# A change to a kernel

A Trainium2 kernel in Tile. Each change is traced through the code before it is run; then its result is given, and at the end why.

## The inputs

From the reference program:

~~~python
kernel_name = 'mk_adaln_d1_jaxref_r4_bd4b18'
~~~

The reference program's inputs, by name, type and shape:

~~~text
L0_attn_x: float32 [8, 1024, 256]
L0_attn_A: float32 [256, 256]
L0_attn_B: float32 [256, 256]
L0_attn_C: float32 [256, 256]
L0_attn_gamma: float32 [256]
L0_attn_beta: float32 [256]
L0_ffn_wf: float32 [256, 256]
L0_ffn_uf: float32 [256, 256]
L0_ffn_bf: float32 [256]
L0_ffn_wi: float32 [256, 256]
L0_ffn_ui: float32 [256, 256]
L0_ffn_bi: float32 [256]
L0_ffn_wc: float32 [256, 256]
L0_ffn_uc: float32 [256, 256]
L0_ffn_bc: float32 [256]
L0_ffn_wo: float32 [256, 256]
L0_ffn_uo: float32 [256, 256]
L0_ffn_bo: float32 [256]
L0_ffn_in_c: float32 [256]
L0_c: float32 [8, 256]
L0_wmod: float32 [256, 1536]
~~~

## The kernel

This version passes the check below. Parts that the changes do not touch are left out, as marked.

~~~python
from collections import deque
from contextlib import ExitStack
import concourse.bass as bass
import concourse.tile as tile
from concourse import mybir
from concourse.masks import make_identity
from concourse._compat import with_exitstack
F32 = mybir.dt.float32
I32 = mybir.dt.int32
AF = mybir.ActivationFunctionType
ALU = mybir.AluOpType
AX = mybir.AxisListType
PSUM = bass.MemoryType.PSUM
DRAM = bass.MemoryType.DRAM
P = 128
NB = 8
S = 1024
D = 256
KC = D // P
J = 16
L = S // J
WARM = 52
UNIT = 8
GROUP = 16
NGROUP = L // GROUP
TOL = 2.0 ** -20
EPS = 1e-5
IDLE = 3
FLOOR = 0.25
W32 = 32
Q = P // W32
@with_exitstack
def adaln_kernel(
    ctx: ExitStack,
    tc: tile.TileContext,
    x: bass.AP,
# ... lines 37 to 50 left out
    wo: bass.AP,
    uo: bass.AP,
    bo: bass.AP,
    in_c: bass.AP,
    c: bass.AP,
    wmod: bass.AP,
    out: bass.AP,
):
    nc = tc.nc
    ctx.enter_context(tc.manual_schedule())
    const = ctx.enter_context(tc.tile_pool(name="const", bufs=1))
    big = ctx.enter_context(tc.tile_pool(name="big", bufs=1))
    ld = ctx.enter_context(tc.tile_pool(name="ld", bufs=6))
    late = ctx.enter_context(tc.tile_pool(name="late", bufs=1))
    gates_p = ctx.enter_context(tc.tile_pool(name="gates_p", bufs=5))
    cpool = ctx.enter_context(tc.tile_pool(name="cpool", bufs=2))
    small = ctx.enter_context(tc.tile_pool(name="small", bufs=3))
    dram = ctx.enter_context(tc.tile_pool(name="dram", bufs=1, space=DRAM))
    psum = ctx.enter_context(tc.tile_pool(name="psum", bufs=1, space=PSUM))
    rings = {"rec": deque(["r0", "r1"]), "mm": deque(["m0", "m1", "m2"]), "gate": deque(["y0", "y1", "y2"])}
    def shaped(t, shape):
        n = 1
        for v in shape[1:]:
            n *= v
        t = t[: shape[0], :n]
        return t.rearrange("p (a b) -> p a b", a=shape[1]) if len(shape) == 3 else t
    def bank_at(place, shape, name):
        return shaped(psum.tile([P, 512], F32, tag=place, name=name), shape)
    def bank(shape, name, tag="mm"):
        ring = rings[tag]
        ring.rotate(-1)
        return bank_at(ring[-1], shape, name)
    def rec_bank(wide=False):
        return bank([P, KC, NB * J], "rec", "mm" if wide else "rec")
    def load_tile(name):
        return ld.tile([P, 2, D], F32, tag="ld", name=name)
    T = big.tile([P, KC, NB, L * J], F32, name="T")
    H = big.tile([P, KC, NB, L * J], F32, name="H")
    E = big.tile([P, KC, NB, J + 1], F32, name="E")
    def at_step(s):
        return slice(s * J, (s + 1) * J)
    idle = gates_p.tile([P, 2, D], F32, tag="gate", name="idle")
    nc.vector.memset(idle[:, 0, :], 0.0)
    idle_ps = bank([P, D], "idle_ps", "rec")
    def idle_mm():
        nc.tensor.matmul(idle_ps, idle[:, 0, :P], idle[:, 0, :], start=True, stop=True)
    for _ in range(IDLE):
        idle_mm()
    ident = const.tile([P, P], F32, name="ident")
    make_identity(nc, ident)
    mhalf = const.tile([P, 4], F32, name="mhalf")
    nc.gpsimd.memset(mhalf, -0.5)
    ones = const.tile([P, 1], F32, name="ones")
    nc.gpsimd.memset(ones, 1.0)
    nc.gpsimd.memset(E, 0.0)
    wT = {n: const.tile([P, KC, D], F32, name=f"{n}T") for n in
          ("A", "B", "C", "wf", "uf", "wi", "ui", "wc", "uc", "wo", "uo")}
    bias = {n: const.tile([P, KC], F32, name=f"{n}_col") for n in ("bf", "bi", "bc", "in_c")}
    first = {n: const.tile([P, KC], F32, name=f"{n}_first") for n in ("bf", "bi", "bc")}
    bo_bc = const.tile([P, D], F32, name="bo_bc")
    mods = const.tile([P, 4, NB], F32, name="mods")
    spare = const.tile([P, 6, 4, D], F32, name="spare")
    scT = const.tile([P, KC, NB], F32, name="scT")
    scR = const.tile([P, KC, P], F32, name="scR")
    rows = dram.tile([NB, 3, D], F32, name="rows")
    h1_rows = dram.tile([NB, S, D], F32, name="h1_rows")
    h2_rows = dram.tile([NGROUP * NB, Q, P, 2 * D // Q], F32, name="h2_rows")
    def unit_rows(t, b, u):
        rows = t[b].rearrange("(j s) d -> j s d", j=J)[:, u * UNIT : (u + 1) * UNIT]
        return rows if u >= 2 * (NGROUP - 1) else rows.rearrange("j s d -> s j d")
    def by_step(t):
        return t.rearrange("b (j s) d -> (b j) s d", j=J)
    def x_place(u):
        spots = {2: (0, 2), 3: (0, 3), 4: (1, 3)}
        if u == 0:
            return [gates_p.tile([P, 2, D], F32, tag="gate", name="x0") for _ in range(4)]
        if u == 1:
            return [cpool.tile([P, 2, D], F32, tag="c", name="x1") for _ in range(2)]
        if u in spots:
            k, pair = spots[u]
            t = H[:, k, :, pair * 2 * P : (pair + 1) * 2 * P]
        else:
            return [spare[:, 2 * (u - 5) + i] for i in range(2)]
        return [t[:, :4, :], t[:, 4:, :]]
    flat = spare[:, :3].rearrange("p u r d -> p (u r d)").rearrange("p (n m) -> p n m", m=P)
    sums = {n: flat[:, 4 * i : 4 * i + 4, :] for i, n in enumerate(("wi", "ui", "wc", "uc", "wf", "uf"))}
    h_sums = [spare[:, 3, 2 * i : 2 * i + 2, :].rearrange("p r (b m) -> p (r b) m", b=2) for i in range(2)]
    c_sums = spare[:, 4, 0:2, :].rearrange("p r (b m) -> p (r b) m", b=2)
    gb_rows = [spare[:, 4, 2 + i, :] for i in range(2)]
    ga_rows = [spare[:, 5, 2 * i : 2 * i + 2, :] for i in range(2)]
    def load_mod(col, queue):
        w = load_tile(f"wm_{col}")
        queue.dma_start(w, wmod[:, col * D : (col + 1) * D].rearrange("(k p) j -> p k j", p=P))
        return w
    def load_weight(src, name, queue):
        w = load_tile(f"{name}_nat")
        queue.dma_start(w, src.rearrange("(o p) i -> p o i", p=P))
        return w
    def silu_c():
        pair = load_tile("c_sb")
        c_sb, sig = pair[:NB, 0, :], pair[:NB, 1, :]
        nc.scalar.dma_start(c_sb, c)
        return c_sb, sig
    def silu_t(c_sb, sig):
        nc.scalar.activation(sig, c_sb, AF.Sigmoid)
        nc.vector.tensor_tensor(sig, c_sb, sig, ALU.mult)
        ps = bank([P, KC, NB], "scT_ps")
        for k in range(KC):
            nc.tensor.transpose(ps[:, k, :], sig[:, k * P : (k + 1) * P], ident[:NB, :NB])
        idle_mm()
        nc.vector.tensor_copy(
            scR.rearrange("p k (b j) -> p k b j", b=NB),
            ps.unsqueeze(3).to_broadcast([P, KC, NB, J]),
        )
        nc.scalar.copy(scT, ps)
    def mod_rows(w, i):
        ps = bank([P, D], f"row_ps_{i}", "gate")
        for k in range(KC):
            nc.tensor.matmul(ps, scR[:, k, :], w[:, k, :], start=(k == 0), stop=(k == KC - 1))
        if i == 0:
            nc.scalar.copy(row_mod[:, 0, :], ps)
        else:
            nc.scalar.add(row_mod[:, 1, :], ps, 1.0)
    def mod_cols(w, i, j0):
        ps = bank([P, 2, NB], f"mod_ps_{i}", "gate")
        for o in range(KC):
# ... lines 177 to 181 left out
            if o == KC - 1:
# ... lines 183 to 185 left out
                else:
                    nc.scalar.add(dst, ps, 1.0)
            yield 4
    def gate_rows(wa, wb, gm):
        ps = bank([NB, 2, D], "gate_ps", "rec")
        for g, w in enumerate((wa, wb)):
            for k in range(KC):
                nc.tensor.matmul(
                    ps[:, g, :], scT[:, k, :], w[:, k, :], start=(k == 0), stop=(k == KC - 1)
                )
        sgn, mag = load_tile("sgn")[:NB, :, :], load_tile("mag")[:NB, :, :]
        nc.vector.tensor_scalar(sgn, ps, 0.0, 2.0, ALU.is_ge, ALU.mult)
        nc.vector.tensor_scalar(sgn, sgn, -1.0, None, ALU.add)
# ... lines 199 to 207 left out
    def weight_sums(name):
        w, z = wT[name], sums[name]
        a11, a21, a12, a22 = (w[:, k, m * P : (m + 1) * P] for k in range(KC) for m in range(2))
        for dst, a, b, op in ((z[:, 0, :], a21, a22, ALU.add), (z[:, 1, :], z[:, 0, :], a11, ALU.subtract),
                              (z[:, 2, :], a11, a21, ALU.subtract), (z[:, 3, :], a12, z[:, 1, :], ALU.subtract)):
            nc.gpsimd.tensor_tensor(dst, a, b, op)
    def token_sums(engine, dst, v):
        engine.tensor_tensor(
            dst[:, 0:2, :], v[:, :, P:], v[:, 0, :].rearrange("p (n c) -> p n c", n=2), ALU.subtract
        )
        engine.tensor_tensor(dst[:, 2, :], v[:, 1, P:], dst[:, 0, :], ALU.subtract)
        engine.tensor_tensor(dst[:, 3, :], v[:, 1, :P], dst[:, 2, :], ALU.subtract)
    def transposed(name, w, tag, copy=None):
        ps = bank([P, KC, D], f"{name}_ps", tag)
        for k in range(KC):
            for o in range(KC):
                nc.tensor.transpose(
                    ps[:, k, o * P : (o + 1) * P], w[:, o, k * P : (k + 1) * P], ident
                )
            if k == KC - 1:
                (copy or nc.scalar.copy)(wT[name], ps)
            yield 2
    def whole(parts):
        for _ in parts:
            pass
# ... lines 233 to 247 left out
    def stats(dst, src, tag):
        st = small.tile([P, 6], F32, tag=f"st{tag}", name=f"st{tag}")
        nc.vector.bn_stats(st, src)
        nc.vector.bn_aggr(dst, st)
    def rstd_of(mv, n, tag):
        v = small.tile([P, n], F32, tag=f"v{tag}", name=f"v{tag}")
        nc.vector.tensor_scalar(v, mv[:, :, 1], EPS, None, ALU.add)
        r = small.tile([P, n], F32, tag=f"r{tag}", name=f"r{tag}", bufs=6)
        nc.gpsimd.tensor_tensor(r, v, mhalf[:, :n], ALU.pow)
        return r
    class FirstNorm:
        def __init__(self, keep=False):
            self.keep, self.tiles, self.ends, self.known, self.tp = keep, [], {}, {}, {}
        def load(self, s0, t):
            n = t.shape[1]
            nc.sync.dma_start(t, by_step(x)[:, s0 : s0 + n, :])
            self.tiles += [(s0 + q, t[:, q, :]) for q in range(n)]
            if self.keep:
                self.ends[s0 + n - 1] = (s0, t)
        def load_unit(self, u, parts=None):
            for i, t in enumerate(x_place(u)):
                if parts is None or i in parts:
                    self.load(u * UNIT + i * t.shape[1], t)
        def measure(self, i):
            if i >= len(self.tiles):
                return
            n = 2 if i < UNIT else 4
            if i % n == 0:
                self.mv = small.tile([P, 4, 2], F32, tag="mv1", name="mv1", bufs=6)[:, :n, :]
            stats(self.mv[:, i % n, :], self.tiles[i][1], "1")
            if i % n == n - 1:
                r = rstd_of(self.mv, n, "1")
                for q in range(n):
                    self.known[i - i % n + q] = (self.mv[:, q, 0:1], r[:, q : q + 1])
        def shift(self, i):
            if i >= len(self.tiles):
                return
            row, (m, r) = self.tiles[i][1], self.known.pop(i)
            nc.vector.scalar_tensor_tensor(
                row, row, m, row_mod[:, 1, :], ALU.subtract, ALU.mult
            )
            nc.vector.scalar_tensor_tensor(row, row, r, row_mod[:, 0, :], ALU.mult, ALU.add)
            if self.tiles[i][0] in self.ends:
                s0, t = self.ends[self.tiles[i][0]]
                nc.sync.dma_start(by_step(h1_rows)[:, s0 : s0 + t.shape[1], :], t)
        def turn(self, i):
            if i >= len(self.tiles):
                return
            tp = self.tp[i] = bank([P, KC, P], "tp1", "gate")
            for k in range(KC):
                nc.tensor.transpose(
                    tp[:, k, :], self.tiles[i][1][:, k * P : (k + 1) * P], ident
                )
        def place(self, i):
            if i in self.tp:
                nc.scalar.copy(T[:, :, :, at_step(self.tiles[i][0])], split(self.tp.pop(i)))
    def seed_b(s, wide=False):
        ps = rec_bank(wide)
        for k in range(KC):
            for m in range(KC):
                nc.tensor.matmul(
                    ps[:, m, :], wT["B"][:, k, m * P : (m + 1) * P], T[:, k, :, at_step(s)],
                    start=(k == 0 and m == 0), stop=False, skip_group_check=True,
                )
        return ps
    def seed_h(s):
        ps = rec_bank()
        nc.scalar.copy(split(ps), H[:, :, :, at_step(s)])
        return ps
    def split(ps):
        return ps.rearrange("p k (b j) -> p k b j", b=NB)
    def keep_b(ps, s):
        nc.scalar.copy(H[:, :, :, at_step(s)], split(ps))
    def add_a(ps, src):
        for k in range(KC):
            for m in range(KC):
                nc.tensor.matmul(
                    ps[:, m, :], wT["A"][:, k, m * P : (m + 1) * P], src[:, k, :, :],
                    start=False, stop=(k == KC - 1), skip_group_check=True,
                )
    starts, ends = E[:, :, :, 0:J], E[:, :, :, 1 : J + 1]
    class Sweep:
        def __init__(self, keep, direct=0):
            self.keep, self.direct, self.src, self.ps = keep, direct, starts, {}
            self.single = False
        def seed(self, s):
            if s < L and s not in self.ps:
                self.ps[s] = seed_b(s) if s < self.direct else seed_h(s)
        def step(self, s):
            ps = self.ps.pop(s)
            add_a(ps, self.src)
            if not self.single:
                self.seed(s + 1)
            if self.keep:
                dst = H[:, :, :, at_step(s)]
            elif s == L - 1:
                dst = ends
            else:
                dst = split(load_tile("h")[:, :, : NB * J])
            nc.scalar.activation(dst, split(ps), AF.Tanh)
            if self.single:
                self.seed(s + 1)
            self.src = dst
        def one_bank(self):
            self.single = True
            ring = rings["rec"]
            return ring.popleft()
    class Behind:
        def __init__(self):
            self.xt, self.py, self.r3, self.po, self.o = {}, {}, {}, {}, {}
            self.ct, self.ut, self.h1, self.turned, self.mv = {}, {}, {}, {}, {}
            self.act, self.half, self.gb, self.ga = {}, {}, {}, {}
            self.banks, self.late_act, self.y = {}, {}, {}
        def take_banks(self, other=None):
            self.other = other
            free = ["m0", "m1", "m2", other if other is not None else rings["rec"][-1]]
            self.banks = dict(zip(("py", "x2", "x1", "po"), free))
        def hand_back(self):
            return self.other
        def at(self, i):
            g, b = divmod(i, NB)
            return g, b, slice(g * 2 * P, (g + 1) * 2 * P)
        def load(self, i, halves=(0, 1), pool=None):
            g, b, _ = self.at(i)
            for name, to, src in (("xt", self.xt, x), ("h1", self.h1, h1_rows)):
                if i not in to:
                    if pool is None:
                        to[i] = load_tile(name)
                    else:
                        to[i] = pool.tile([P, 2, D], F32, tag="gate", name=name)
                for q in halves:
                    nc.sync.dma_start(to[i][:, q, :], unit_rows(src, b, 2 * g + q))
        def load_ga(self, i, place=None):
            g, b, _ = self.at(i)
            self.ga[i] = ga_rows[i % 2] if place is None else place
            nc.sync.dma_start(
                self.ga[i].rearrange("p a d -> p (a d)"),
                rows[b, 0:2, :].rearrange("a d -> (a d)").partition_broadcast(P),
            )
        def load_gb(self, i):
            g, b, _ = self.at(i)
            self.gb[i] = gb_rows[i % 2]
            nc.sync.dma_start(self.gb[i], rows[b, 2, :].partition_broadcast(P))
        def add_beta(self, i):
            g, b, _ = self.at(i)
            nc.gpsimd.tensor_tensor(
                self.xt[i], self.xt[i],
                self.ga[i][:, 1, :].unsqueeze(1).to_broadcast([P, 2, D]), ALU.add,
            )
        def reorder(self, i):
            g, b, cols = self.at(i)
            if g < NGROUP - 1:
                return
            for k in range(KC):
                nc.gpsimd.tensor_copy(
                    T[:, k, b, cols].rearrange("p (q j s) -> p q j s", q=2, j=J),
                    H[:, k, b, cols].rearrange("p (q s j) -> p q j s", q=2, j=J),
                )
        def project_seed(self, i):
            self.py[i, (0, 1)] = py = bank_at(self.banks["py"], [P, 2, D], "py")
            nc.scalar.copy(py, self.h1[i])
        def project(self, i, halves=(0, 1)):
            g, b, _ = self.at(i)
            h = T if g == NGROUP - 1 else H
            shape = [P, len(halves), D]
            seeded = (i, halves) in self.py
            if not seeded:
                self.py[i, halves] = (
                    bank_at(self.banks["py"], shape, "py") if self.banks else bank(shape, "py")
                )
            py = self.py[i, halves]
            for n, q in enumerate(halves):
                cq = slice((2 * g + q) * P, (2 * g + q + 1) * P)
                for k in range(KC):
                    nc.tensor.matmul(
                        py[:, n, :], h[:, k, b, cq], wT["C"][:, k, :],
                        start=(not seeded and n == 0 and k == 0), stop=(k == KC - 1),
                        skip_group_check=True,
                    )
                yield
            if not seeded:
                h1 = self.h1[i]
                nc.vector.tensor_tensor(
                    py, py, h1[:, halves[0] : halves[0] + len(halves), :], ALU.add
                )
        def norm_b(self, i, halves=(0, 1)):
            py, n = self.py.pop((i, halves)), len(halves)
            g, b, cols = self.at(i)
            mv = small.tile([P, 2, 2], F32, tag="mv2", name="mv2")[:, :n, :]
            for m in range(n):
                stats(mv[:, m, :], py[:, m, :], "2")
            self.half[i] = rstd_of(mv, n, "2")
            yield
            for m, q in enumerate(halves):
                nc.vector.scalar_tensor_tensor(
                    T[:, q, b, cols], py[:, m, :], mv[:, m, 0:1], self.ga[i][:, 0, :],
                    ALU.subtract, ALU.mult,
                )
        def norm_c(self, i, halves=(0, 1)):
            g, b, cols = self.at(i)
            n, xt, r = len(halves), self.xt[i], self.half.pop(i)
            places = [xt[:, q, :] if halves == (0,) else H[:, q, b, cols] for q in halves]
            for m, q in enumerate(halves):
                nc.vector.scalar_tensor_tensor(
                    places[m], T[:, q, b, cols], r[:, m : m + 1], xt[:, q, :], ALU.mult, ALU.add
                )
            yield
            mv3 = self.mv[i] = small.tile([P, 2, 2], F32, tag="mv3", name="mv3")[:, :n, :]
            for m, row in enumerate(places):
                stats(mv3[:, m, :], row, "3")
            self.half[i] = rstd_of(mv3, n, "3")
        def norm_d(self, i, halves=(0, 1)):
            n, mv3, r3 = len(halves), self.mv.pop(i), self.half.pop(i)
            nmr = small.tile([P, 2], F32, tag="nmr", name="nmr", bufs=6)[:, :n]
            nc.vector.scalar_tensor_tensor(nmr, mv3[:, :, 0], -1.0, r3, ALU.mult, ALU.mult)
            for m, q in enumerate(halves):
                self.r3[i, q] = (nmr[:, m : m + 1], r3[:, m : m + 1])
        def norms(self, i, halves=(0, 1)):
            whole(self.norm_b(i, halves))
            whole(self.norm_c(i, halves))
            self.norm_d(i, halves)
        def second_rows(self, i):
            g, b, cols = self.at(i)
            row = gates_p.tile([P, 2 * D], F32, tag="gate", name="row")
            for q in range(2):
                nmr, r3 = self.r3.pop((i, q))
                nc.scalar.activation(
                    row.rearrange("p (a q k f) -> p q k a f", a=Q, q=2, k=KC)[:, q],
                    H[:, q, b, cols].rearrange("p (k a f) -> p k a f", k=KC, a=Q),
                    AF.Identity, bias=nmr, scale=r3,
                )
            nc.sync.dma_start(
                h2_rows[i].rearrange("a p e -> p a e"), row.rearrange("p (a e) -> p a e", a=Q)
            )
        def near_rows(self, i):
            g, b, cols = self.at(i)
            for q in range(2):
                nmr, r3 = self.r3.pop((i, q))
                nc.scalar.activation(
                    T[:, q, b, cols], H[:, q, b, cols], AF.Identity, bias=nmr, scale=r3
                )
        def near(self, i):
            g, b, cols = self.at(i)
            tp = bank([P, KC, 2 * P], "tp2")
            for q in range(2):
                for k in range(KC):
                    nc.tensor.transpose(
                        tp[:, k, q * P : (q + 1) * P],
                        T[:, q, b, g * 2 * P + k * P : g * 2 * P + (k + 1) * P], ident,
                    )
            self.turned[i] = tp
            for k in range(KC):
                self.second(i, k)
        def second_back(self, i):
            g, b, cols = self.at(i)
            nc.sync.dma_start(
                T[:, :, b, cols],
                h2_rows[i].rearrange("a (m t) e -> (a m) (t e)", t=Q)
                .rearrange("p (c e) -> p c e", c=KC),
            )
        def second_turn(self, i, k):
            g, b, cols = self.at(i)
            if k == 0:
                self.turned[i] = gates_p.tile([P, KC, 2 * P], F32, tag="gate", name="turned")
            pieces = T[:, :, b, cols].rearrange("p c (t q k f) -> p k c t q f", t=2, q=2, k=KC)
            nc.vector.transpose(
                self.turned[i][:, k, :].rearrange("p (q m c t) -> p c t q m", q=2, m=W32, c=2),
                pieces[:, k],
            )
        def second(self, i, k):
            g, b, cols = self.at(i)
            nc.scalar.activation(
                T[:, k, b, cols], self.turned[i][:, k, :], AF.Identity,
                bias=mods[:, k, b : b + 1], scale=mods[:, 2 + k, b : b + 1],
            )
        def h_sum(self, i):
            g, b, cols = self.at(i)
            token_sums(nc.gpsimd, h_sums[i % 2], T[:, :, b, cols])
        names = (("wi", "ui", "bi", AF.Sigmoid), ("wc", "uc", "bc", AF.Tanh),
                 ("wf", "uf", "bf", AF.Sigmoid))
        def results(self, i):
            if i not in self.y:
                a, b, c = (bank_at(f"y{n}", [P, 2, 2 * P], f"y{n}") for n in range(3))
                self.y[i] = [(a[:, 0, :], b[:, 0, :]), (a[:, 1, :], b[:, 1, :]), (c[:, 0, :], c[:, 1, :])]
                self.whole_y = a, b, c
            return self.y[i]
        def gates_x(self, i, which):
            g, b, cols = self.at(i)
            y = self.results(i)
            for m in range(KC):
                for q in which:
                    for k in range(KC):
                        nc.tensor.matmul(
                            y[q][m], wT[self.names[q][0]][:, k, m * P : (m + 1) * P],
                            T[:, k, b, cols], start=(q == 0 or q == 2 and m == 0) and k == 0,
                            stop=(k == KC - 1), skip_group_check=True,
                        )
        M1, M2, M3, M4, M5, M6, M7 = (0, 0), (2, 2), (7, 3), (3, 7), (4, 4), (5, 6), (6, 5)
        def operand(self, i, state):
            g, b, cols = self.at(i)
            v = self.ct[g] if state else T[:, :, b, cols]
            z = c_sums if state else h_sums[i % 2]
            return [v[:, k, n * P : (n + 1) * P] for k in range(KC) for n in range(2)] + [
                z[:, n, :] for n in range(4)
            ]
        def product(self, i, n, state, which, dst, fresh=False):
            name = self.names[n][1 if state else 0]
            w, z = wT[name], sums[name]
            blocks = [w[:, k, m * P : (m + 1) * P] for k in range(KC) for m in range(2)] + [
                z[:, m, :] for m in range(4)
            ]
            nc.tensor.matmul(
                dst, blocks[which[0]], self.operand(i, state)[which[1]],
                start=fresh, stop=True, skip_group_check=True,
            )
        def gates(self, i):
# ... lines 564 to 571 left out
            ya, yb, yc = (t.rearrange("p n (r c) -> p n r c", r=2) for t in self.whole_y)
            def put(gates, state, which, place):
                for n in gates:
                    if place < 2:
                        dst = x_of[n][:, place, :]
                        self.product(i, n, state, which, dst, fresh=n // 2 not in begun)
                        begun.add(n // 2)
                    else:
                        m, half = divmod(place - 2, 2)
                        dst = y[n][m][:, half * P : (half + 1) * P]
                        self.product(i, n, state, which, dst)
            def both(gates, which, place):
                for state in parts:
                    put(gates, state, which, place)
            late_act = self.late_act[i] = gates_p.tile([P, KC, 2 * P], F32, tag="gate", name="act")
            kept = late_act.rearrange("p k (n c) -> p (k n) c", n=2)
            def views(gates, m, half):
                if len(gates) == 2:
                    return x2, (ya, yb)[m][:, :, half, :], kept[:, 0:2, :]
                return x1, yc[:, m : m + 1, half, :], kept[:, 2:3, :]
            def copy(gates, m):
                xs, block, twice = views(gates, m, 0)
                nc.scalar.copy(block, xs[:, :, 0, :])
                if m == 0:
                    nc.scalar.copy(twice, xs[:, :, 1, :])
            def add(gates, m):
                xs, block, twice = views(gates, m, 1)
                nc.vector.tensor_tensor(block, xs[:, :, 0, :], twice, ALU.add)
            for state in parts:
                for which, place in ((self.M1, 0), (self.M5, 1)):
                    for gates in (duo_, one):
                        put(gates, state, which, place)
            copy(duo_, 0)
            copy(one, 0)
# ... lines 606 to 609 left out
            yield "sums"
            add(duo_, 0)
            yield "sums"
            add(one, 0)
            both(duo_, self.M7, 0)
            both(one, self.M7, 0)
# ... lines 616 to 619 left out
            yield "last sums"
            add(duo_, 1)
            add(one, 1)
            yield "last"
            both(duo_, self.M4, 4)
            both(one, self.M3, 3)
            both(one, self.M4, 4)
        def gate_acts(self, i):
# ... lines 628 to 630 left out
            for n in range(3):
                if n == 2 and i in self.late_act:
                    act.append(self.late_act.pop(i))
                else:
                    act.append(gates_p.tile([P, KC, 2 * P], F32, tag="gate", name="act"))
# ... lines 636 to 643 left out
        def state(self, i):
            g, b, cols = self.at(i)
            ai, ag, af = self.act.pop(i)
            if b == 0:
                ct = self.ct[g] = cpool.tile([P, KC, 2 * P], F32, tag="c", name="ct")
                for m in range(KC):
                    nc.vector.scalar_tensor_tensor(
                        ct[:, m, :], af[:, m, :], bias["in_c"][:, m : m + 1], ai[:, m, :],
                        ALU.mult, ALU.add,
                    )
            else:
                ct = self.ct[g]
                nc.vector.tensor_tensor(af, af, ct, ALU.mult)
                nc.vector.tensor_tensor(ct, af, ai, ALU.add)
            if b < NB - 1:
                token_sums(nc.vector, c_sums, ct)
        def last_c(self, g, where):
            ct = self.ct.pop(g)
            pu = bank_at(where, [P, 2, D], "pu")
            for q in range(2):
                for k in range(KC):
                    nc.tensor.matmul(
                        pu[:, q, :], ct[:, k, q * P : (q + 1) * P], wT["uo"][:, k, :],
                        start=(q == 0 and k == 0), stop=(k == KC - 1), skip_group_check=True,
                    )
            ut = self.ut[g] = late.tile([P, 2, D], F32, tag="ut", name="ut")
            nc.vector.tensor_tensor(ut, pu, bo_bc.unsqueeze(1).to_broadcast([P, 2, D]), ALU.add)
        def out_mm(self, i, where=None, split=None):
            g, b, cols = self.at(i)
            po = self.po.setdefault(i, [])
            for q in range(2):
                cq = slice((2 * g + q) * P, (2 * g + q + 1) * P)
                if split is not None:
                    po.append(bank_at(split[q], [P, 2, D], "po"))
                elif where is not None:
                    po.append(po[0] if q else bank_at(where, [P, 2, D], "po"))
                for k in range(KC):
                    nc.tensor.matmul(
                        po[q][:, q, :], T[:, k, b, cq], wT["wo"][:, k, :],
                        start=(split is not None or where is not None) and k == 0,
                        stop=(k == KC - 1), skip_group_check=True,
                    )
                yield
        def out_seed(self, i):
            po = bank_at(self.banks["po"], [P, 2, D], "po")
            self.po[i] = [po, po]
            nc.scalar.copy(po, self.ut[i // NB])
        def out_tanh(self, i):
            o = self.o[i] = load_tile("o")
            nc.scalar.activation(o, self.po.pop(i)[0], AF.Tanh)
        def out_mul(self, i):
            o = self.o[i]
            row = self.gb.pop(i).unsqueeze(1).to_broadcast([P, 2, D])
            nc.vector.tensor_tensor(o, o, row, ALU.mult)
        def out_end(self, i):
            g, b, cols = self.at(i)
            nc.gpsimd.tensor_tensor(H[:, :, b, cols], H[:, :, b, cols], self.o.pop(i), ALU.add)
            for q in range(2):
                self.store(i, q, nc.sync)
        def store(self, i, q, queue):
            g, b, cols = self.at(i)
            queue.dma_start(unit_rows(out, b, 2 * g + q), H[:, q, b, cols])
        gb_all = T[:, 0, :, 0:D]
        def load_gb_all(self):
            for b in range(NB):
                nc.sync.dma_start(self.gb_all[:, b, :], rows[b, 2, :].partition_broadcast(P))
        def last_add(self, i, q=slice(0, 2)):
            part = self.po[i][q.start][:, q, :]
            nc.vector.tensor_tensor(part, part, self.ut[self.at(i)[0]][:, q, :], ALU.add)
            nc.scalar.activation(part, part, AF.Tanh)
        def last_mul(self, i):
            g, b, cols = self.at(i)
            po, row = self.po.pop(i), self.gb_all[:, b, :].unsqueeze(1)
            if i < NGROUP * NB - 1:
                o = load_tile("o")
                nc.vector.tensor_tensor(o, po[0], row.to_broadcast([P, 2, D]), ALU.mult)
                nc.gpsimd.tensor_tensor(H[:, :, b, cols], H[:, :, b, cols], o, ALU.add)
                self.store(i, 0, nc.sync)
                return
            halves = [(po[q][:, q, :], H[:, q, b, cols]) for q in range(2)]
            o = load_tile("o")
            nc.vector.tensor_tensor(o[:, 0, :], halves[0][0], row[:, 0, :], ALU.mult)
            nc.gpsimd.tensor_tensor(halves[0][1], halves[0][1], o[:, 0, :], ALU.add)
            self.store(i, 0, nc.sync)
            nc.vector.tensor_tensor(halves[1][0], halves[1][0], row[:, 0, :], ALU.mult)
            nc.vector.tensor_tensor(halves[1][1], halves[1][1], halves[1][0], ALU.add)
            self.store(i, 1, nc.scalar)
        def finish(self, i0, ready):
            n = NGROUP * NB
            b = self.banks
            places = deque([rings["rec"][0], b["py"]] + ["y0", "y1", "y2"] + [b["po"]])
            for i in range(i0 + 1, n - 1):
                whole(self.out_mm(i, places.popleft()))
            for i in range(i0, n + 1):
# ... lines 738 to 748 left out
                if i == n - 1:
                    self.last_add(i, slice(1, 2))
                    self.store(i - 2, 1, nc.scalar)
                    self.store(i - 1, 1, nc.sync)
        def run(self, sweep=None, make=None, compare=None, ready=lambda: None):
            n = NGROUP * NB
            lag = 3
            steps = deque(range(GROUP, L)) if sweep is not None else ()
            checks = []
            def step():
                if steps:
                    s = steps.popleft()
                    sweep.step(s)
                    if s == L - 1:
                        checks.append(compare())
            def have(i):
                return 0 <= i < n
            def whole_norms(i):
                whole(self.project(i, (1,)))
                g, b, cols = self.at(i)
                nc.gpsimd.tensor_copy(H[:, 0, b, cols], self.xt[i][:, 0, :])
                self.norms(i, (1,))
            def fill():
                for i in range(2):
                    step()
                    whole_norms(i)
                self.load(3)
                step()
                make(8)
                step()
                self.near_rows(0)
                make(8)
                step()
                self.near(0)
                whole(self.project(2))
                self.norms(2)
                self.load_ga(3)
                make(99)
                weight_sums("uf")
                self.gates_x(0, (0,))
                step()
                self.near_rows(1)
                self.gates_x(0, (1,))
                step()
                self.near(1)
                self.gates_x(0, (2,))
                self.add_beta(3)
                self.h_sum(1)
                step()
            def steps_of(t):
                if t < NB + lag:
                    return 3
                return 3 if t % NB == lag else 1
            if sweep is None:
                self.take_banks()
                self.load_ga(0)
                self.load(0)
                self.add_beta(0)
            else:
                fill()
                late_w = [(nm, load_weight(w, nm, nc.sync)) for nm, w in (("wo", wo), ("uo", uo))]
                self.take_banks(sweep.one_bank())
                rings["late"] = deque([self.banks["x2"], self.banks["x1"]])
            for t in range(0 if sweep is None else lag, n + lag):
                j, o = t - lag, t - lag - NB
                later, cur, far, turn = (have(i) for i in (t + 1, t, t - 1, t - 2))
                norm, first_slot = far, sweep is not None and t == lag
                if first_slot:
                    norm = turn = False
                if sweep is None and j == 0:
                    self.gates_x(0, (0, 1, 2))
                gates = self.gates(j) if j > 0 else iter(())
                project = self.project(t) if cur else iter(())
                places = {0: "", 1: "a", 2: "ad", 3: "abd", 4: "abcd"}[steps_of(t) if steps else 0]
                norm_b = self.norm_b(t - 1) if norm else iter(())
                norm_c = self.norm_c(t - 1) if norm else iter(())
                def step_at(place):
                    if place in places:
                        step()
                if later:
                    self.load(t + 1)
                outs = iter(())
                if have(o):
                    self.load_gb(o)
                    self.out_seed(o)
                    outs = self.out_mm(o)
                if t == 3 * NB:
                    self.load_gb_all()
                if j == 0:
                    self.gate_acts(j)
                    self.state(j)
                next(gates, None)
                if first_slot:
                    for nm, w in late_w:
                        whole(transposed(nm, w, "late"))
                        next(project)
                        step_at("ab"[nm == "uo"])
                elif j == 0:
                    pass
                else:
                    step_at("a")
                if not places:
                    next(outs, None)
                next(norm_b, None)
                next(norm_b, None)
                if cur and (t > lag or sweep is None and t > 0):
                    self.project_seed(t)
                if later:
                    self.load_ga(t + 1)
                if have(o - 1):
                    self.out_mul(o - 1)
                    self.out_end(o - 1)
                next(gates, None)
                if j % NB == 0:
                    if j > 0:
                        step_at("b")
                    next(gates, None)
                next(norm_c, None)
                if later:
                    self.add_beta(t + 1)
                    self.reorder(t + 1)
                if j % NB != 0:
                    next(gates, None)
                if turn:
                    self.second_turn(t - 2, 0)
                next(gates, None)
                if turn:
                    self.second_turn(t - 2, 1)
                    for k in range(KC):
                        self.second(t - 2, k)
                    self.h_sum(t - 2)
                next(gates, None)
                next(norm_c, None)
                if norm:
# ... lines 883 to 895 left out
                if far:
                    self.second_rows(t - 1)
                    self.second_back(t - 1)
                if have(o):
                    self.out_tanh(o)
                step_at("d")
                if j == n - 1:
                    whole(self.out_mm(o + 1, self.banks["x2"]))
                if have(j) and j % NB == NB - 1:
                    self.last_c(j // NB, self.banks["x1"] if j == n - 1 else self.banks["po"])
                if j == n - 1:
# ... lines 907 to 911 left out
    xs = [gates_p.tile([P, 2, D], F32, tag="gate", name="xs") for _ in range(2)]
    wm = {1: load_mod(1, nc.sync), 0: load_mod(0, nc.scalar)}
    norm.load(L - WARM, xs[0])
    nat = {"B": load_weight(B, "B", nc.sync)}
    norm.load(L - WARM + 2, xs[1])
    nat["A"] = load_weight(A, "A", nc.sync)
    nat["C"] = load_weight(C, "C", nc.sync)
    for half, more in enumerate(((("wi", wi), ("wc", wc)), (("wf", wf), ("ui", ui), ("uc", uc)))):
        norm.load_unit(2, (half,))
        for n, w in more:
            nat[n] = load_weight(w, n, nc.sync)
    for u in range(3, UNIT):
        norm.load_unit(u)
    silu_t(c_sb, sig)
    row_mod = late.tile([P, 2, D], F32, tag="ut", name="row_mod")
    def between(*names):
        for n in names:
            whole(transposed(n, nat[n], "rec"))
# ... lines 930 to 935 left out
    for i in range(2):
        norm.shift(i)
        norm.turn(i)
        if i == 0:
            between("C")
        norm.place(i)
    def gate_tables():
        wa, wb = load_mod(2, nc.sync), load_mod(5, nc.sync)
        gm = load_tile("gm")[:NB, :, :]
        nc.sync.dma_start(gm[:, 0, :], gamma.partition_broadcast(NB))
        nc.sync.dma_start(gm[:, 1, :], beta.partition_broadcast(NB))
        nc.sync.dma_start(bo_bc, bo.partition_broadcast(P))
        for n, v in (("bf", bf), ("bi", bi), ("bc", bc), ("in_c", in_c)):
            nc.sync.dma_start(bias[n], v.rearrange("(k p) -> p k", p=P))
        yield
        yield
        for _ in gate_rows(wa, wb, gm):
            yield
    def weights():
        todo = [("uf", uf), (3, None), (4, None), (None, None)]
        ahead = deque()
        def fetch():
            while todo and len(ahead) < 4:
                n, w = todo.pop(0)
                if n is None:
                    ahead.append((n, None))
                elif w is None:
                    ahead.append((n, load_mod(n, nc.sync)))
                else:
                    ahead.append((n, load_weight(w, n, nc.sync)))
        fetch()
        yield 0
        while ahead:
            n, w = ahead.popleft()
            if n is None:
                parts = first_bias()
            elif n in (3, 4):
# ... lines 973 to 977 left out
    def make(records):
        while records > 0:
            n = next(made, None)
            if n is None:
                return
            records -= n
    tables, made = gate_tables(), weights()
    def ahead(i):
        norm.shift(i + 4)
        norm.measure(i + 8)
    ps = {}
    for i in range(2):
# ... lines 990 to 994 left out
        if i == 1:
            norm.place(2)
        keep_b(ps[s], s)
        between(*(("wi", "wc"), ("wf", "ui", "uc"))[i])
# ... lines 999 to 1004 left out
    for s in range(L - WARM, L):
# ... lines 1006 to 1014 left out
        norm.turn(m + 3)
        norm.place(m + 3)
        ahead(m)
        if s + 2 < L:
# ... lines 1019 to 1024 left out
    for _ in tables:
        pass
    behind = Behind()
    for s in range(GROUP):
        sweep.step(s)
        norm.turn(WARM + 3 + s)
        norm.place(WARM + 3 + s)
        ahead(WARM + s)
        if s == 0:
            next(made)
        if s == 6:
            for i in range(3):
                behind.load_ga(i, spare[:, 3, 0:2, :] if i == 2 else None)
        if 1 <= s <= 5:
            weight_sums(("wi", "ui", "wc", "uc", "wf")[s - 1])
        if s == 5:
            for i in range(2):
                behind.load(i, (0,), gates_p)
        if s == UNIT:
            for i in range(2):
                behind.load(i, (1,))
            behind.add_beta(0)
            behind.load(2)
        if s in (10, 12):
            i = (s - 10) // 2
            whole(behind.project(i, (0,)))
            behind.norms(i, (0,))
            behind.add_beta(i + 1)
        elif s > 10:
            make(8 if s > 11 else 4)
    flag = const.tile([1, 1], I32, name="flag")
    def compare():
        diff, near = load_tile("diff"), load_tile("near")
        diff, near = (
            t.rearrange("p k d -> p (k d)")[:, : KC * NB * J].rearrange("p (a j) -> p a j", j=J)
            for t in (diff, near)
        )
        nc.vector.tensor_tensor(
            diff, H[:, :, :, at_step(L - 1)].rearrange("p k b j -> p (k b) j"),
            E[:, :, :, 1:].rearrange("p k b j -> p (k b) j"), ALU.subtract,
        )
        nc.vector.tensor_scalar(near, diff, TOL, None, ALU.is_le)
        nc.vector.scalar_tensor_tensor(near, diff, -TOL, near, ALU.is_ge, ALU.mult)
        count = small.tile([P, 1], F32, tag="count", name="count")
        nc.vector.tensor_reduce(count, near, AX.XY, ALU.add)
        yield
        total = bank_at(behind.banks["x1"], [1, 1], "total")
        nc.tensor.matmul(total, count, ones, start=True, stop=True)
        nc.vector.tensor_scalar(flag, total, float(P * KC * NB * J), None, ALU.not_equal)
    again = []
    def ready():
        again.append(nc.values_load(flag[0:1, 0:1], min_val=0, max_val=1))
        engines = [mybir.EngineType[n] for n in ("PE", "Activation", "DVE", "Pool", "SP")]
        tc.mark_branch_hint_location("again", "LikelyTaken", engines)
    behind.run(sweep, make, compare, ready)
    rings["rec"].append(behind.hand_back())
    with tc.If(again[0] == 0, preferred_fallthrough_block=False, label="again") as once:
        pass
    with once.Else():
        row_mod = late.tile([P, 2, D], F32, tag="ut", name="row_mod")
        for i in range(2):
            mod_rows(load_mod(i, nc.sync), i)
        for u in range(L // UNIT):
            redo = FirstNorm()
            for q in range(0, UNIT, 2):
                redo.load(u * UNIT + q, load_tile("xs"))
            for i in range(UNIT):
                redo.measure(i)
            for i in range(UNIT):
                redo.shift(i)
                redo.turn(i)
                redo.place(i)
            for s in range(u * UNIT, (u + 1) * UNIT):
                keep_b(seed_b(s), s)
# ... lines 1099 to 1105 left out
_INS = ['L0_attn_x', 'L0_attn_A', 'L0_attn_B', 'L0_attn_C', 'L0_attn_gamma', 'L0_attn_beta',
# ... lines 1107 to 1109 left out
_OUTS = [((NB, S, D), 'float32')]
def kernel(**inputs):
# ... lines 1112 to 1118 left out
    for name in _INS:
        a = _np.ascontiguousarray(inputs[name])
        arrays[f"in_{name}_dram"] = a
        args.append(nc.dram_tensor(f"in_{name}_dram", a.shape, _mybir.dt.from_np(a.dtype), kind="ExternalInput").ap())
    for i, (shape, dtype) in enumerate(_OUTS):
        dt = _mybir.dt.from_np(_np.dtype(dtype))
        args.append(nc.dram_tensor(f"out_{i}_dram", shape, dt, kind="ExternalOutput").ap())
# ... lines 1126 to 1131 left out
~~~

## The check

Each version is built for the chip and then run in the instruction-level simulator with its race detector on. The run must end, and the outputs must be finite and agree with the reference within bounds. A version can fail by a data race, a semaphore race, a deadlock, NaN or inf, wrong values, a read of memory that it has not written, or a refusal by the build. The simulator fills memory that was never written with NaN and refuses most reads of bytes that still belong to an earlier tile. Tile gives a tile its slot at its first write; tiles of one tag take their slots in the order in which the code first writes them, while other ready work may be reordered; a deadlock over slots is found when the kernel is built. The race detector takes semaphore waits and drains, with what follows from them, as order. Queue order serves between TensorE's matmuls and transposes, except in the row-tile case below; on another engine it does not order a compute instruction's write after an earlier compute instruction's read, whatever the distance. It also counts as data races, when nothing orders them, two engines on one PSUM bank and 32-partition quadrant, reads included; two matmuls from different row tiles of one tiling mode into one bank and quadrant; and two Pool instructions in which different Q7 cores both read or both write the same 16 partitions, the cores being counted from each operand's start partition. A wait on an engine's compute instruction covers its earlier compute instructions. Most reads of SBUF or PSUM bytes last written under another tensor's name are refused, padding included.

## Change 1, to the kernel above

~~~diff
--- before.py
+++ after.py
@@ -60,7 +60,7 @@
     ctx.enter_context(tc.manual_schedule())
     const = ctx.enter_context(tc.tile_pool(name="const", bufs=1))
     big = ctx.enter_context(tc.tile_pool(name="big", bufs=1))
-    ld = ctx.enter_context(tc.tile_pool(name="ld", bufs=6))
+    ld = ctx.enter_context(tc.tile_pool(name="ld", bufs=1))
     late = ctx.enter_context(tc.tile_pool(name="late", bufs=1))
     gates_p = ctx.enter_context(tc.tile_pool(name="gates_p", bufs=5))
     cpool = ctx.enter_context(tc.tile_pool(name="cpool", bufs=2))
@@ -82,8 +82,12 @@
         return bank_at(ring[-1], shape, name)
     def rec_bank(wide=False):
         return bank([P, KC, NB * J], "rec", "mm" if wide else "rec")
-    def load_tile(name):
-        return ld.tile([P, 2, D], F32, tag="ld", name=name)
+    places_ld, tag_of = {"ld": deque(range(6))}, {"xt": 0, "h1": 1}
+    def load_tile(name, ring="ld"):
+        r = places_ld.get(ring, places_ld["ld"])
+        r.rotate(-1)
+        tag_of[name] = r[-1]
+        return ld.tile([P, 2, D], F32, tag=f"ld{r[-1]}", name=name)
     T = big.tile([P, KC, NB, L * J], F32, name="T")
     H = big.tile([P, KC, NB, L * J], F32, name="H")
     E = big.tile([P, KC, NB, J + 1], F32, name="E")
@@ -359,6 +363,9 @@
             self.act, self.half, self.gb, self.ga = {}, {}, {}, {}
             self.banks, self.late_act, self.y = {}, {}, {}
         def take_banks(self, other=None):
+            a, b = tag_of["xt"], tag_of["h1"]
+            rest = [t for t in places_ld["ld"] if t not in (a, b)]
+            places_ld.update(xt=deque([*rest[:2], a]), h1=deque([rest[2], b]), o=deque(rest[3:]))
             self.other = other
             free = ["m0", "m1", "m2", other if other is not None else rings["rec"][-1]]
             self.banks = dict(zip(("py", "x2", "x1", "po"), free))
@@ -372,18 +379,15 @@
             for name, to, src in (("xt", self.xt, x), ("h1", self.h1, h1_rows)):
                 if i not in to:
                     if pool is None:
-                        to[i] = load_tile(name)
+                        to[i] = load_tile(name, name)
                     else:
                         to[i] = pool.tile([P, 2, D], F32, tag="gate", name=name)
                 for q in halves:
                     nc.sync.dma_start(to[i][:, q, :], unit_rows(src, b, 2 * g + q))
-        def load_ga(self, i, place=None):
+        def load_ga(self, i, what, place=None):
             g, b, _ = self.at(i)
-            self.ga[i] = ga_rows[i % 2] if place is None else place
-            nc.sync.dma_start(
-                self.ga[i].rearrange("p a d -> p (a d)"),
-                rows[b, 0:2, :].rearrange("a d -> (a d)").partition_broadcast(P),
-            )
+            row = self.ga[i, what] = ga_rows[i % 2][:, what, :] if place is None else place[:, what, :]
+            nc.sync.dma_start(row, rows[b, what, :].partition_broadcast(P))
         def load_gb(self, i):
             g, b, _ = self.at(i)
             self.gb[i] = gb_rows[i % 2]
@@ -392,7 +396,7 @@
             g, b, _ = self.at(i)
             nc.gpsimd.tensor_tensor(
                 self.xt[i], self.xt[i],
-                self.ga[i][:, 1, :].unsqueeze(1).to_broadcast([P, 2, D]), ALU.add,
+                self.ga[i, 1].unsqueeze(1).to_broadcast([P, 2, D]), ALU.add,
             )
         def reorder(self, i):
             g, b, cols = self.at(i)
@@ -440,7 +444,7 @@
             yield
             for m, q in enumerate(halves):
                 nc.vector.scalar_tensor_tensor(
-                    T[:, q, b, cols], py[:, m, :], mv[:, m, 0:1], self.ga[i][:, 0, :],
+                    T[:, q, b, cols], py[:, m, :], mv[:, m, 0:1], self.ga[i, 0],
                     ALU.subtract, ALU.mult,
                 )
         def norm_c(self, i, halves=(0, 1)):
@@ -689,7 +693,7 @@
             self.po[i] = [po, po]
             nc.scalar.copy(po, self.ut[i // NB])
         def out_tanh(self, i):
-            o = self.o[i] = load_tile("o")
+            o = self.o[i] = load_tile("o", "o")
             nc.scalar.activation(o, self.po.pop(i)[0], AF.Tanh)
         def out_mul(self, i):
             o = self.o[i]
@@ -782,7 +786,8 @@
                 self.near(0)
                 whole(self.project(2))
                 self.norms(2)
-                self.load_ga(3)
+                self.load_ga(3, 1)
+                self.load_ga(3, 0)
                 make(99)
                 weight_sums("uf")
                 self.gates_x(0, (0,))
@@ -801,8 +806,10 @@
                 return 3 if t % NB == lag else 1
             if sweep is None:
                 self.take_banks()
-                self.load_ga(0)
-                self.load(0)
+                for i in range(2):
+                    self.load_ga(i, 1)
+                    self.load(i)
+                self.load_ga(0, 0)
                 self.add_beta(0)
             else:
                 fill()
@@ -825,7 +832,8 @@
                 def step_at(place):
                     if place in places:
                         step()
-                if later:
+                if first_slot:
+                    self.load_ga(t + 1, 1)
                     self.load(t + 1)
                 outs = iter(())
                 if have(o):
@@ -854,7 +862,7 @@
                 if cur and (t > lag or sweep is None and t > 0):
                     self.project_seed(t)
                 if later:
-                    self.load_ga(t + 1)
+                    self.load_ga(t + 1, 0)
                 if have(o - 1):
                     self.out_mul(o - 1)
                     self.out_end(o - 1)
@@ -867,6 +875,9 @@
                 if later:
                     self.add_beta(t + 1)
                     self.reorder(t + 1)
+                if have(t + 2):
+                    self.load_ga(t + 2, 1)
+                    self.load(t + 2)
                 if j % NB != 0:
                     next(gates, None)
                 if turn:
@@ -1034,7 +1045,8 @@
             next(made)
         if s == 6:
             for i in range(3):
-                behind.load_ga(i, spare[:, 3, 0:2, :] if i == 2 else None)
+                for what in (1, 0):
+                    behind.load_ga(i, what, spare[:, 3, 0:2, :] if i == 2 else None)
         if 1 <= s <= 5:
             weight_sums(("wi", "ui", "wc", "uc", "wf")[s - 1])
         if s == 5:
@@ -1054,10 +1066,8 @@
             make(8 if s > 11 else 4)
     flag = const.tile([1, 1], I32, name="flag")
     def compare():
-        diff, near = load_tile("diff"), load_tile("near")
         diff, near = (
-            t.rearrange("p k d -> p (k d)")[:, : KC * NB * J].rearrange("p (a j) -> p a j", j=J)
-            for t in (diff, near)
+            T[:, 1, b, : KC * NB * J].rearrange("p (a j) -> p a j", j=J) for b in range(2)
         )
         nc.vector.tensor_tensor(
             diff, H[:, :, :, at_step(L - 1)].rearrange("p k b j -> p (k b) j"),
@@ -1078,6 +1088,7 @@
         tc.mark_branch_hint_location("again", "LikelyTaken", engines)
     behind.run(sweep, make, compare, ready)
     rings["rec"].append(behind.hand_back())
+    places_ld["ld"] = deque(range(6))
     with tc.If(again[0] == 0, preferred_fallthrough_block=False, label="again") as once:
         pass
     with once.Else():
~~~

### Trace

1. Hunks in order.
- `ld` goes from `bufs=6`, one tag, to `bufs=1` with tags `ld0`..`ld5`; `load_tile` picks the tag from a deque.
- `take_banks` splits the six tags: three for `xt`, two for `h1`, one for `o`.
- `load` uses the ring of its name. `load_ga` moves one row (`what` 0 or 1) per call, and `add_beta` and `norm_b` read `self.ga[i, 1]` and `self.ga[i, 0]`.
- `out_tanh` uses ring `o`.
- `fill`, the redo prologue and trip `t == lag` get new load calls. Steady trips load `t + 2` after `add_beta(t + 1)`.
- `compare` puts `diff` and `near` in `T[:, 1, 0:2, :256]`.
- The `ld` deque is reset before the If.

2. Ring mechanics and space. `deque(range(6))` rotated by -1 ends in 0, so tags go 0, 1, 2, 3, 4, 5, 0. Each tile is still `[P, 2, D]` F32, 2048 bytes per partition, six in all. Space does not grow.

3. Do the rings overlap? In printed allocation order, from `next(made)` on: `uf`, mod 3, mod 4, `xt2`, `h1_2`, `xt3`, `h1_3`, `wo`, `uo`. Relative to `uf` as slot 0 these take 0, 1, 2, 3, 4, 5, 0, 1, 2. At `take_banks`, `a` = 5, `b` = 0, and the deque reads 3, 4, 5, 0, 1, 2. So `rest` = 3, 4, 1, 2; `xt` = [3, 4, 5], `h1` = [1, 0], `o` = [2]. They are disjoint. The slot of `h1_3` held `uf`, which `make(4)` consumes in the previous loop. The `wo` slot held mod 3, consumed by `make(8)` in the previous loop, before `late_w`. `first_bias` is left out, but extra tiles there would only shift the numbers.

4. Suspicion: trip t = 3 runs `self.load(t + 1)` before the transposes of `late_w`. `h1_4` rotates to slot 1, which is `wo`. Does its DMA form a cycle? It waits for the transposes of `wo` on TensorE. Before those TensorE has `gates_x(0, ...)` and sweep steps, whose loads are already queued; the `wo` and `uo` loads themselves precede `h1_4` on SP. `xt4` goes to slot 3, whose `xt2` was last read in `self.norms(2)`. SP stalls, while `transposed` needs nothing that SP issues later. That gives a delay and an edge from reader to writer, not a loop.

5. Same trip, `load(5)`: `xt5` takes slot 4 (`h1_2`, read in `project(2)`). `h1_5` takes slot 0, `h1_3`, whose reader is the unseeded add at the end of `project(3)`. Two `next(project)` calls run before it, and the third advance is in left-out lines. The add needs `py`, the matmuls and `h1_3`, all issued earlier. SP work behind `h1_5` on this trip is the store of `second_rows(2)` and then `second_back(2)`, needed by `second_turn(2)` at t = 4. On the printed lines no cycle closes. `uo` sits in slot 2, the `o` slot, not written until `out_tanh(0)` at t = 11.

6. Middle trip, t = 20. `load(22)` follows the first `next(norm_c, None)`, which reads `xt[19]` in its first part. The three-slot ring gives `xt22` the slot of `xt19`; 20 and 21 keep theirs. `h1_22` takes the slot of `h1_20`, already read by `project_seed(20)` in the same trip. `add_beta(21)` precedes the load and reads `xt[21]`, written at trip 19. Last trips: `have(t + 2)` stops at t = 125, and t = 126 uses `xt127` from that load. No index is missing.

7. `ga` rows. `load_ga(t + 2, 1)` overwrites the beta row of `ga_rows[t % 2]`, last read by `add_beta(t)` at trip t - 1. `load_ga(t + 1, 0)` overwrites the row that `norm_b(t - 1)` reads; both `next(norm_b, None)` calls stand before it. In first use, `ga[4, 1]` comes with the `first_slot` load, `ga[4, 0]` later in the trip, and `ga[5, 1]` after `add_beta(4)`. `ga[3, 0]`, needed by `norm_b(3)` at t = 4, is replaced only by `ga[5, 0]` after that read. The shapes `[P, D]` match the operands, as in `load_gb`.

8. Does `compare` overwrite live T? Eight steps run in `fill`, leaving 40, and no trip makes more than four. With `steps_of` at 3 for trips 3 to 11, at most 27 have gone by then and one more at 12, so `compare` comes later, about trip 22 at the earliest. Columns 0:256 of b = 0, 1 belong to items 0 and 1, last read by `out_mm` at t = 11 and 12. `load_gb_all` writes plane k = 0 only; `compare` uses plane 1. `diff` is written before the comparisons read it, and `near` is reduced into `count` before the yield. 256 elements rearrange to 16 × 16, as H does. All on VectorE in SBUF, and T is one tensor name. It closes.

9. The `o` ring has one slot. `out_tanh(o)` is issued after `out_mul(o - 1)` and `out_end(o - 1)` in the trip, so the old tile's readers precede the new write. `last_mul` calls `load_tile("o")` on the `ld` deque and starts at slot 3; slot 2 comes sixth. The `finish` loop is partly left out, but `xt` and `h1` readers are spent by then.

10. Early phases under a fixed ring. Startup: `c_sb`, `wm_1`, `wm_0`, B, A, C take 0 to 5, then `wi`, `wc`, `wf`, `ui`, `uc` take 0 to 4. They wait on `silu_t`, `mod_rows` and transposes, none of which needs a later SP load in the printed lines. In the warm sweep `gate_tables` holds `wa`, `wb`, `gm`. The readers of `wa` are TensorE matmuls after two further advances of `tables`. The advancing lines are left out, so their pace stays open rather than found.

11. The redo branch. `take_banks` recomputes from the last `xt` and `h1` tags; these differ, so `rest` has four entries. `xt0`, `xt1`, `xt2` get three slots and `h1_0`, `h1_1` two. `load_ga(0, 1)`, `load_ga(1, 1)` and `load_ga(0, 0)` precede their reads, and `load_ga(1, 0)` follows in trip 0. `h1_2` waits for the unseeded add of `project(0)`, the same form as step 5.

12. Weighing. Nothing printed fails. The riskiest new access is `h1_4` landing on `wo`, closed by its transposes depending only on loads issued before it. What remains is a slot deadlock around the unseen pace of `tables` or the unseen end of `project`. The forecast is a pass, with a deadlock as the likeliest alternative.

Verdict before the run: it passes the check (chance of passing: 66 in 100).

### Result

The version passed the check. It also gave the right result on a Trainium2 chip.

## Why change 1 passed

A near version deadlocked:

~~~text
DeadlockException: Deadlock detected!
Tile diff_4907 (needed by I-4909, InstTensorTensor from kernel.py::1074) is waiting for a slot of tag 'ld4' of pool 'ld' (bufs=1); all of that tag's slots are held by h1_4685.
Tile py_4961 (needed by I-4962, InstTensorCopy from kernel.py::412) is waiting for a slot of tag 'm0' of pool 'psum' (bufs=1); all of that tag's slots are held by py_4810.
If the tiles on a line above must be live at the same time, raise bufs= for their tag or give some of them another tag.
  line 1139, in kernel: with _tile.TileContext(nc) as tc:
~~~

From that version to this one:

~~~diff
--- before.py
+++ after.py
@@ -1067,8 +1067,6 @@
     flag = const.tile([1, 1], I32, name="flag")
     def compare():
-        diff, near = load_tile("diff", "h1"), load_tile("near", "h1")
         diff, near = (
-            t.rearrange("p k d -> p (k d)")[:, : KC * NB * J].rearrange("p (a j) -> p a j", j=J)
-            for t in (diff, near)
+            T[:, 1, b, : KC * NB * J].rearrange("p (a j) -> p a j", j=J) for b in range(2)
         )
         nc.vector.tensor_tensor(
~~~

The easiest place to break was the scratch of `compare`. In the steady loop `self.load(t + 2)` keeps two `h1` tiles live ahead of `project_seed`, and the `h1` ring has exactly two slots.

The near version took `diff` and `near` from that ring with `load_tile("diff", "h1")`. Its message says `diff_4907`, needed by I-4909, waits for `ld4`, held by `h1_4685`. It also says `py_4961`, needed by I-4962, waits for `m0`, held by `py_4810`.

I-4962 is likely `nc.scalar.copy(py, self.h1[i])`, the copy that would release `h1_4685`. `py_4810` is likely released by the VectorE reads in the next trip's `norm_b`. Under `manual_schedule` these stand behind the stuck subtraction on VectorE, so the circle closes. The message does not name those readers.

Here `T[:, 1, b, : KC * NB * J]` for b = 0, 1 needs no slot. Those columns belong to items 0 and 1, last read by `out_mm` in trips 11 and 12. The sweep's last step comes in trip 22 at the earliest, and `load_gb_all` writes plane 0 only. The rule, from the message: a new tile of a tag with `bufs=1` cannot be written until its tag's holder is released. Where the `compare` generator is advanced is left out.

The trace in hindsight. The forecast was right. Step 8 decided it, by closing the reuse of T. It did not ask what slots `compare` would otherwise need, which is the fault of the near version.

Step 6 is false in "stops at t = 125, and t = 126 uses `xt127`": NGROUP is 64 / 16 = 4, so n = 4 × 8 = 32. The last load of this kind is at t = 29, and t = 30 uses `xt31`. Its conclusion stands.

Step 12 ranked `h1_4` on the slot of `wo` first; the near version broke at `compare`.

Steps 3, 5, 9 and 10 rested partly on left-out lines: `first_bias`, the third advance of `project`, `finish` and the pace of `tables`. The build and the pass settle the slot doubts of steps 5 and 10.

To carry over. When a tag's slots are split into small rings with loads issued further ahead, count the live tiles at every other user of the ring. A scratch tile there deadlocks if the holder's release depends on work queued behind the scratch's first write; reused scratch in a long-lived tensor needs its last reader checked instead.
